# A change to a kernel

A Trainium2 kernel in raw Bass. Each change is traced through the code before it is run; then its result is given, and at the end why.

## The inputs

From the reference program:

~~~python
kernel_name = 'mk_decoder_postln_d1_seqx_r8_9a57c4'
~~~

The reference program's inputs, by name, type and shape:

~~~text
x: float32 [2, 256, 512]
ctx_4096: float32 [2, 512, 512]
L0_attn_ln_w: float32 [512]
L0_attn_ln_b: float32 [512]
L0_attn_Wq: float32 [512, 512]
L0_attn_Wk: float32 [128, 512]
L0_attn_Wv: float32 [128, 512]
L0_attn_Wo: float32 [512, 512]
L0_xattn_x1_scale: float32 [1]
L0_xattn_x1_zp: float32 [1]
L0_xattn_x2_scale: float32 [1]
L0_xattn_x2_zp: float32 [1]
L0_ffn_gate_qweight: int32 [64, 1376]
L0_ffn_gate_scales: float32 [4, 1376]
L0_ffn_gate_qzeros: int32 [4, 172]
L0_ffn_gate_g_idx: int32 [512]
L0_ffn_up_qweight: int32 [64, 1376]
L0_ffn_up_scales: float32 [4, 1376]
L0_ffn_up_qzeros: int32 [4, 172]
L0_ffn_up_g_idx: int32 [512]
L0_ffn_down_qweight: int32 [172, 512]
L0_ffn_down_scales: float32 [10, 512]
L0_ffn_down_qzeros: int32 [10, 64]
L0_ffn_down_g_idx: int32 [1376]
~~~

## The kernel

This version passes the check below. Parts that the changes do not touch are left out, as marked.

~~~python
from contextlib import ExitStack
import concourse.bass as bass
from concourse import mybir
F32, BF16, FP16, I32 = mybir.dt.float32, mybir.dt.bfloat16, mybir.dt.float16, mybir.dt.int32
ALU, ACT, AX = mybir.AluOpType, mybir.ActivationFunctionType, mybir.AxisListType
P = 128
B, S, D = 2, 256, 512
TILES = B * S // P
TPB = S // P
DC = D // P
HEADS, KV, DH = 32, 8, 16
REP = HEADS // KV
QKC = (HEADS + KV) * DH // P
WQ, WK, WV = 0, HEADS * DH, (HEADS + KV) * DH
WALL = (HEADS + 2 * KV) * DH
SET = 8
SETS = HEADS // SET
PAIRS = SET // 2
KROWS = 4 * DH + 2
INTER = 1376
FC = -(-INTER // P)
GU, GD = D // P, INTER // P
MAGIC = 12582912.0
QB = 127.0
LN_EPS = 1e-5
ACT_MIN = 1e-5
PIECES = [(0, 512), (512, 512), (1024, INTER - 1024)]
def fwidth(j):
    return min(P, INTER - j * P)
def down_rows(j):
    if j < 8:
        return j, 8
    if j < 10:
        return 1024 + (j - 8), 2
    return 1280, 1
def gather_units():
    return [("gu", (m, c, p)) for p in range(len(PIECES)) for m in range(2) for c in range(DC)] + \
           [("down", j) for j in range(FC)]
def post_steps(b):
    return [(k, b) for k in ("attn_max", "attn_round", "attn_T", "attn_proj", "attn_ln", "ln_T", "ctx_mm", "ctx_ln", "x2_T")]
LEAD = 6
SLOTS = B * SETS * PAIRS
DOWN_EARLY = 5
DOWN_CUTS = [(0, 4), (4, 8), (8, FC)]
def spread(steps, first, last):
    return [(first + n * (last - first) // len(steps), step) for n, step in enumerate(steps)]
def make_plan():
    plan = [("const", 0), ("wsum", 0), ("ln1", 0), ("xqT", 0), ("xqT", 1), ("wscale", 0), ("ln1", 1), ("xqT", 2), ("xqT", 3),
            ("weights", 0), ("rowscale", 0), ("rowscale", 1), ("indices", 0)]
    plan += [("qk", (b, c)) for b in range(B) for c in (QKC - 1, *range(QKC - 1))] + [("qk_end", 0)]
    plan += [("v", t) for t in range(TILES)] + [("split", 0), ("ints", 0)]
    maxima = [("max", (s, q, pair)) for s in range(B * SETS) for q in range(TPB) for pair in range(PAIRS)]
    def max_steps(first, last):
        out = []
        for kind, (s, q, pair) in maxima[first:last]:
            out.append((kind, (s, q, pair)))
            if pair == PAIRS - 1:
                out.append(("max_end", (s, q)))
                if q == TPB - 1:
                    out.append(("maxT", s))
        return out
    extra = {z: [] for z in range(SLOTS + 1)}
    gather = gather_units()
    gu, down = gather[:6 * 4], gather[6 * 4:]
    half = SLOTS // B
    for z, step in spread(gu, 0, half) + spread(post_steps(0), half + 2, half + 9) + spread(down[:DOWN_EARLY], half, SLOTS):
        extra[z].append(step)
    ffn = [("ffn", (0, j)) for j in range(FC)]
    for z, step in spread(ffn[:6], half + 10, SLOTS):
        extra[z].append(step)
    ffn = ffn[6:]
    down = down[DOWN_EARLY:]
    lead = max_steps(0, 2 * LEAD)
    ctx = [("ctx_prep", (b, c)) for b in range(B) for c in range(2)]
    plan += lead[:4] + ctx[:1] + lead[4:8] + ctx[1:2] + lead[8:12] + [("onehots", 0)] + ctx[2:3] + lead[12:] + ctx[3:] + [("split_end", 0)]
    for z in range(SLOTS):
        ms = max_steps(2 * (z + LEAD), 2 * (z + LEAD) + 2)
        plan += ms[:1] + [("st", (z // 2, z % 2))] + ms[1:]
        e = list(extra[z])
        plan += e[:1]
        if z % 2 == 0 and z >= 2:
            plan += [("pv", z // 2 - 1)]
        if z % PAIRS == 1 and z > PAIRS:
            plan += [("norm", z // PAIRS - 1)]
        plan += e[1:]
        if z in (2, 3):
            plan += [("ctx_sum", z - 2)]
    plan += [("pv", SLOTS // 2 - 1), ("norm", B * SETS - 1)]
    post = post_steps(1)
    fill = ffn + down[:2] + [("down_mm", (0, 0, c)) for c in range(2)] + down[2:4] + [("down_mm", (0, 0, 2)), ("down_out", (0, 0))] + \
        [("down_mm", (0, 1, c)) for c in range(3)] + [("down_out", (0, 1))]
    fill = ffn[:] + [down[0], down[1], down[2], down[3], down[4], down[5]]
    for u in range(TPB):
        fill += [("down_mm", (0, u, c)) for c in range(3)] + [("down_out", (0, u))]
    for n, step in enumerate(post):
        k0, k1 = n * len(fill) // len(post), (n + 1) * len(fill) // len(post)
        plan += [step] + fill[k0:k1]
    plan += [("ffn", (1, j)) for j in range(FC)]
    for u in range(TPB):
        plan += [("down_mm", (1, u, c)) for c in range(3)]
    plan += [("down_out", (1, u)) for u in range(TPB)]
    return plan
def decoder_layer(nc, x, ctx, wT, woT, ln_w, ln_b, qscal, gidx, sc_all, zq_all, qg, qu, qd, cst, shifts, out):
    plan = make_plan()
    with ExitStack() as stack:
        def sb(name, shape, dt):
            return stack.enter_context(nc.sbuf_tensor(name, shape, dt))
        def sem(name):
            return stack.enter_context(nc.semaphore(name))
# ... lines 110 to 139 left out
        ctx_raw = w_gu[:, 0, 0:3, :].rearrange("p c n -> p (c n)")[:, 0:B * DC * D].rearrange(
            "p (b c n) -> p b c n", b=B, c=DC)
        qk_halves = w_up_flat[:, 0:(QKC + 1) * 2 * S // 2].bitcast(FP16).rearrange(
            "p (c a t) -> p c a t", a=2, c=QKC + 1)
        packed = [w_gu[:, m, DC - 1, :].bitcast(I32) for m in range(2)]
        packed_down = sb("packed_down", [P, 3, D], I32)
# ... lines 146 to 156 left out
        ones = sb("ones", [P, P], F32)
        ones16 = sb("ones16", [P, P], BF16)
        rowcode = sb("rowcode", [P, 3, P], F32)
        gix = sb("gix", [P, 19], I32)
# ... lines 161 to 171 left out
        recip = sb("recip", [P, 2, 2, PAIRS], F32)
        scal = sb("scal", [P, 4], F32)
        gate_act = trig
        diag = probs_flat[:, 0:TILES * P].rearrange("p (u t) -> p u t", u=TILES)
        w_abs = probs_flat[:, DC * D:2 * DC * D].rearrange("p (c n) -> p c n", c=DC)
        def tmp16(u):
            return tmp[:, u, 0, 0:D // 2].bitcast(BF16)
        magic = small[:, 0:1]
        half_neg = small[:, 1:2]
        top, mid = small[:, 2:3], small[:, 3:4]
        inv_n = small[:, 4:8]
        wsum = small[:, 8:12]
# ... lines 184 to 186 left out
        inv_s = small[:, 24:26]
# ... lines 188 to 190 left out
        st_bank = stack.enter_context(nc.psum_tensor("st_bank", [P, 4, 512], F32))
        dve_bank = [stack.enter_context(nc.psum_tensor(f"dve_bank{i}", [P, 512], F32)) for i in range(2)]
        pv_bank = stack.enter_context(nc.psum_tensor("pv_bank", [P, 512], F32))
        act_bank = stack.enter_context(nc.psum_tensor("act_bank", [P, 512], F32))
        in_x, in_w, in_wo, in_gb, in_cst, in_s = [sem(f"in_x{b}") for b in range(B)], sem("in_w"), sem("in_wo"), sem("in_gb"), sem("in_cst"), sem("in_s")
        in_ctx, in_q, in_sc, in_qd, in_trig = [sem(f"in_ctx{b}") for b in range(B)], sem("in_q"), sem("in_sc"), sem("in_qd"), sem("in_trig")
# ... lines 197 to 201 left out
        abank_full, abank_done = sem("abank_full"), sem("abank_done")
        wsum_ready, wscale_ready, w_scaled = sem("wsum_ready"), sem("wscale_ready"), sem("w_scaled")
        w_ready = sem("w_ready")
        const_ready = sem("const_ready")
# ... lines 206 to 212 left out
        ctx_step, ctx_ready = sem("ctx_step"), sem("ctx_ready")
# ... lines 214 to 228 left out
        scratch = nc.dram_tensor("qk_scratch", [B, QKC + 1, P, 2, S], FP16, kind="Internal").ap()
# ... lines 230 to 232 left out
        for kind, i in plan:
# ... lines 234 to 236 left out
        def wait_taken(eng, item):
            eng.wait_ge(pair_free[item % 2], item // 2 + 1)
        def wait_exp(eng, n, part):
            wait_taken(eng, st_items["st", (n, part)])
        block = stack.enter_context(nc.Block())
        taken = {}
        n = 0
        for kind, i in plan:
            for item in {"xqT": [i], "v": [i], "onehots": range(3), "maxT": [i], "attn_T": range(TPB),
                         "ln_T": range(TPB), "x2_T": range(TPB)}.get(kind, ()):
                n += 1
                taken[kind, i, item] = n
        def unit_size(unit):
            kind, i = unit
            return (P, PIECES[i[2]][1]) if kind == "gu" else (fwidth(i), D)
        class Ring:
            def __init__(self, slots):
                self.n, self.slots = 0, slots
            def fill(self, eng, free):
                if self.n >= self.slots:
                    eng.wait_ge(free, self.n - self.slots + 1)
                self.n += 1
                return (self.n - 1) % self.slots
            def take(self, eng, full):
                self.n += 1
                eng.wait_ge(full, self.n)
                return (self.n - 1) % self.slots
        class Pairs:
            def __init__(self):
                self.n = 0
            def fill(self, pe):
                if self.n >= 2:
                    pe.wait_ge(pair_free[self.n % 2], self.n // 2)
                self.n += 1
                return (self.n - 1) % 2
            def take(self, eng=None):
                self.n += 1
                if eng is not None:
                    eng.wait_ge(pair_full, self.n)
                return (self.n - 1) % 2
        @block.sync
        def _(sp):
            xt = x.rearrange("b (u p) d -> p (b u) d", p=P)
            sp.dma_start(state[:, 0:TPB, :], xt[:, 0:TPB, :]).then_inc(in_x[0], 16)
            sp.dma_start(gb[:, 0, :], ln_w.partition_broadcast(P)).then_inc(in_gb, 16)
            sp.dma_start(gb[:, 1, :], ln_b.partition_broadcast(P)).then_inc(in_gb, 16)
            sp.dma_start(ident[:, :], cst[:, 0:P]).then_inc(in_cst, 16)
            sp.dma_start(w_raw, wT).then_inc(in_w, 16)
            sp.dma_start(state[:, TPB:, :], xt[:, TPB:, :]).then_inc(in_x[1], 16)
            sp.dma_start(wo_raw, woT).then_inc(in_wo, 16)
            sp.dma_start(trig[:, :, :], cst[:, P:P + 2 * S]).then_inc(in_trig, 16)
            sp.dma_start(scal[:, :], qscal).then_inc(in_s, 16)
            sp.dma_start(shift[:, :], shifts).then_inc(in_s, 16)
            sp.dma_start(gix[:, :], gidx).then_inc(in_s, 16)
            sp.dma_start(zq[96:P, :], zq_all).then_inc(in_sc, 16)
            sp.dma_start(rowcode[:, :, :], cst[:, P + 2 * S:4 * P + 2 * S]).then_inc(in_s, 16)
            halves = 0
            for kind, i in plan:
                if kind == "qk":
                    b, c = i
                    halves += 1
                    sp.wait_ge(halves_ready, halves)
                    n = 2 if c == QKC - 1 else 1
                    sp.dma_start(scratch[b, c:c + n].rearrange("c p a t -> p c (a t)"),
                                 qk_halves[:, c:c + n, :, :].rearrange("p c a t -> p c (a t)")).then_inc(scratch_ready, 16)
                    if halves % QKC == 0:
                        sp.wait_ge(scratch_ready, 16 * halves)
                        for r, a, kc in ((0, 0, QKC - 1), (1, 0, QKC), (2, 1, QKC), (3, 1, QKC - 1)):
                            dst = qk_stack[DH * r:DH * (r + 1), b, :, :]
                            src = scratch[b, :, :, a, :].rearrange("c (j d) t -> d (c j) t", d=DH)
                            sp.dma_start(dst[:, 0:HEADS, :], src[:, 0:HEADS, :]).then_inc(stack_ready[b], 16)
                            sp.dma_start(dst[:, HEADS:, :], src[:, kc * KV:(kc + 1) * KV, :]).then_inc(stack_ready[b], 16)
                if kind == "weights":
                    for b in range(B):
                        sp.dma_start(ctx_raw[:, b, :, :], ctx[:, b, :, :]).then_inc(in_ctx[b], 16)
                if kind == "rowscale" and i == B - 1:
                    sp.wait_ge(w_ready, 2)
                    sp.dma_start(s_f32[0:96, :], sc_all).then_inc(in_sc, 16)
                    sp.dma_start(packed[0], qg).then_inc(in_q, 16)
                    sp.dma_start(packed[1], qu).then_inc(in_q, 16)
                    sp.dma_start(packed_down[:, :, :], qd).then_inc(in_qd, 16)
                if kind == "maxT":
                    s = i
                    sp.wait_ge(abank_done, taken["maxT", s, s])
                    b, h0 = s // SETS, SET * (s % SETS)
                    for a in range(2):
                        sp.dma_start(qk_stack[4 * DH + a:4 * DH + a + 1, b, h0:h0 + SET, :],
                                     maxT[SET * a:SET * (a + 1), s % 2, :]).then_inc(m_stacked[s % 2], 16)
                if kind == "down_out":
                    b, u = i
                    t = TPB * b + u
                    sp.wait_ge(out_ready, t + 1)
                    sp.dma_start(out.rearrange("b (u p) d -> p (b u) d", p=P)[:, t, :],
                                 state[:, t, :]).then_inc(stored, 16)
            sp.wait_ge(stored, 16 * TILES)
        @block.tensor
        def _(pe):
            ring, aring, pairs = Ring(2), Ring(1), Pairs()
            rows = [0]
            def transpose_rows(k):
                rows[0] += 1
                pe.wait_ge(rowq_ready, rows[0])
                aring.fill(pe, abank_done)
                dst = act_bank[:, 0:D // 2].bitcast(BF16)
                src = tmp16(k)
                for c in range(DC):
                    last = pe.transpose(dst[:, c * P:(c + 1) * P], src[:, c * P:(c + 1) * P], ident16[:, :])
                last.then_inc(abank_full, 1)
            for kind, i in plan:
                if kind == "wscale":
                    pe.wait_ge(wsum_ready, 4)
                    k = ring.fill(pe, bank_free)
                    pe.matmul(dve_bank[k][:, 0:4], ones[:, :], wsum, start=True, stop=True).then_inc(bank_full, 1)
                if kind == "xqT":
                    if i == 0:
                        pe.wait_ge(const_ready, 1)
                    transpose_rows(i % TPB)
                if kind == "rowscale":
                    b = i
                    pe.wait_ge(diag_ready, b + 1)
                    k = ring.fill(pe, bank_free)
                    for u in range(TPB):
                        last = pe.matmul(dve_bank[k][:, u * P:(u + 1) * P], ones[:, :], diag[:, TPB * b + u, :], start=True, stop=True)
                    last.then_inc(bank_full, 1)
                if kind == "qk":
                    b, c = i
                    pe.wait_ge(w_ready, 1)
                    pe.wait_ge(abank_done, taken["xqT", TPB * b + TPB - 1, TPB * b + TPB - 1])
                    k = ring.fill(pe, bank_free)
                    for a, w in enumerate((w_q, w_swap)):
                        for kc in range(DC):
# ... lines 368 to 370 left out
                if kind == "v":
                    aring.fill(pe, abank_done)
                    for kc in range(DC):
                        last = pe.matmul(act_bank[:, 0:P], rowT[:, kc, i * P:(i + 1) * P], w_q[:, kc, WV:WALL],
                                         start=(kc == 0), stop=(kc == DC - 1))
                    last.then_inc(abank_full, 1)
                if kind == "ctx_sum":
                    pe.wait_ge(ctx_ready, 2 * (i + 1))
                    k = ring.fill(pe, bank_free)
                    for kc in range(DC):
                        last = pe.matmul(dve_bank[k][:, :], ones16[:, :], ctx_q[:, i, kc, :],
                                         start=(kc == 0), stop=(kc == DC - 1))
                    last.then_inc(bank_full, 1)
                if kind == "onehots":
                    pe.wait_ge(onehotT_ready, 1)
                    for n0 in range(0, 19, 8):
                        aring.fill(pe, abank_done)
                        n1 = min(19, n0 + 8)
                        dst = act_bank[:, :].bitcast(BF16)
                        for n in range(n0, n1):
                            last = pe.transpose(dst[:, (n - n0) * P:(n - n0 + 1) * P], onehotT[:, n, :], ident16[:, :])
                        last.then_inc(abank_full, 1)
                if kind == "max":
                    s, q, pair = i
                    b, h0 = s // SETS, SET * (s % SETS)
                    if i == (SETS * b, 0, 0):
                        pe.wait_ge(stack_ready[b], 16 * 8)
                    k = ring.fill(pe, bank_free)
                    for e in range(2):
                        h = h0 + 2 * pair + e
                        last = pe.matmul(dve_bank[k][:, e * S:(e + 1) * S], qk_stack[0:4 * DH, b, h, q * P:(q + 1) * P],
                                         qk_stack[0:4 * DH, b, HEADS + h // REP, :], start=True, stop=True)
                    last.then_inc(bank_full, 1)
                if kind == "maxT":
                    pe.wait_ge(m_ready, TPB * (i + 1))
                    aring.fill(pe, abank_done)
                    dst = act_bank[:, :].bitcast(FP16)
                    for q in range(TPB):
                        last = pe.transpose(dst[0:2 * SET, q * P:(q + 1) * P],
                                            mhalf[:, q, :, :].rearrange("p a h -> p (a h)"), identh[:, :])
                    last.then_inc(abank_full, 1)
                if kind in ("gu", "down"):
                    if kind == "gu":
                        m, c, piece = i
                        n0, nn = PIECES[piece]
                        col, kk = DC * m + c, P
                        if i == (0, 0, 0):
                            pe.wait_ge(abank_done, taken["onehots", 0, 2])
                            pe.wait_ge(srows_ready, 1)
                            pe.wait_ge(z_ready, 1)
                    else:
                        n0, nn, col, kk = 0, D, 2 * DC + i, fwidth(i)
                    zeros, scales = s_rows[96:P, n0:n0 + nn], s_rows[0:96, n0:n0 + nn]
                    if kind == "down":
                        zeros, scales = (s_rows[rows_, 0:8 * P].rearrange("p (v i) -> p v i", i=P)[:, :, 0:D // 8]
                                         for rows_ in (slice(96, P), slice(0, 96)))
                    n = units.index((kind, i))
                    a = pairs.fill(pe)
                    pe.matmul(st_bank[0:kk, 2 * a, 0:nn], onehot[96:P, col, 0:kk], zeros,
                              start=True, stop=False, tile_position=(96, 0))
                    pe.matmul(st_bank[0:kk, 2 * a + 1, 0:nn], onehot[0:96, col, 0:kk], scales, start=True, stop=True)
                    pe.wait_ge(nib_ready, n + 1)
                    pe.matmul(st_bank[0:kk, 2 * a, 0:nn], ident16[0:kk, 0:kk], nib16[0:kk, n % 2, 0:nn],
                              start=False, stop=True).then_inc(pair_full, 1)
                if kind == "st":
                    n, part = i
                    s, kc = n // TPB, n % TPB
                    b, h0 = s // SETS, SET * (s % SETS)
                    if kc == 0 and part == 0:
                        pe.wait_ge(m_stacked[s % 2], 32 * (s // 2 + 1))
                    a = pairs.fill(pe)
                    for e in range(2):
                        h = h0 + 2 * (2 * part + e)
                        last = pe.matmul(st_bank[:, 2 * a + e, :], qk_stack[0:KROWS, b, HEADS + h // REP, kc * P:(kc + 1) * P],
                                         qk_stack[0:KROWS, b, h:h + 2, :], start=True, stop=True)
                    last.then_inc(pair_full, 1)
                if kind == "pv":
# ... lines 448 to 450 left out
                    if n == 0:
                        pe.wait_ge(abank_done, taken["v", TILES - 1, TILES - 1])
                    if kc == 0 and s >= 1:
                        pe.wait_ge(oT_ready, s)
# ... lines 455 to 474 left out
                if kind == "attn_proj":
                    for u in range(TPB):
                        t = TPB * i + u
                        pe.wait_ge(w_ready, 2)
                        pe.wait_ge(abank_done, taken["attn_T", i, u])
                        k = ring.fill(pe, bank_free)
                        for kc in range(DC):
# ... lines 482 to 487 left out
                if kind == "ctx_mm":
                    for u in range(TPB):
                        t = TPB * i + u
                        pe.wait_ge(abank_done, taken["ln_T", i, u])
                        k = ring.fill(pe, bank_free)
                        for kc in range(DC):
                            last = pe.matmul(dve_bank[k][:, 0:1], rowT[:, kc, t * P:(t + 1) * P], ones16[:, 0:1],
                                             start=(kc == 0), stop=(kc == DC - 1))
                        last.then_inc(bank_full, 1)
# ... lines 497 to 500 left out
                        last.then_inc(bank_full, 1)
                if kind == "x2_T":
                    for u in range(TPB):
                        t = TPB * i + u
                        pe.wait_ge(x2_ready, t + 1)
                        aring.fill(pe, abank_done)
                        for c in range(DC):
                            last = pe.transpose(act_bank[:, c * P:(c + 1) * P], state[:, t, c::DC], ident[:, :])
                        last.then_inc(abank_full, 1)
                if kind == "ffn":
                    b, j = i
                    if j == 0:
                        pe.wait_ge(abank_done, taken["x2_T", b, TPB - 1])
                    if j % 4 == 0:
                        pe.wait_ge(wgu_ready, 2 * DC * (j // 4 + 1))
# ... lines 516 to 522 left out
                if kind == "down_mm":
# ... lines 524 to 529 left out
                    if cut == 0 and b == 0:
                        if u == 0:
                            pe.wait_ge(oT_ready, B * SETS)
                        else:
                            pe.wait_ge(down_free, u)
                    if cut == 0 and b > 0:
                        down_k = ring.fill(pe, bank_free)
                    bank = dve_bank[down_k] if b > 0 else pv_bank
                    for j in range(j0, j1):
                        w = fwidth(j)
                        last = pe.matmul(bank[:, :], hT[0:w, j, u * P:(u + 1) * P], w_down[j][0:w, :],
                                         start=(j == 0), stop=(j == FC - 1))
                    if j1 == FC:
                        last.then_inc(bank_full if b > 0 else down_full, 1)
        @block.scalar
        def _(act):
            aring, pairs = Ring(1), Pairs()
            counts = {"norm": 0}
            def scale_rows(src):
                for u in range(TPB):
                    counts["norm"] += 1
                    act.wait_ge(norm_ready, counts["norm"])
                    act.activation(tmp[:, u, 1, :], src(u), ACT.Copy, scale=amax[:, u, 2:3]).then_inc(scaled_ready, 1)
            def evacuate_rows(t):
                aring.take(act, abank_full)
                act.activation(rowT[:, :, t * P:(t + 1) * P],
                               act_bank[:, 0:D // 2].bitcast(BF16).rearrange("p (c t) -> p c t", c=DC),
                               ACT.Copy).then_inc(abank_done, 1)
            def cast(n):
                kk, nn = unit_size(units[n])
                act.wait_ge(unpacked, n + 1)
                if n >= 2:
                    wait_taken(act, st_items[units[n - 2]])
                act.activation(nib16[0:kk, n % 2, 0:nn], nibbles[0:kk, n % 2, 0:nn], ACT.Copy).then_inc(nib_ready, 1)
            for kind, i in plan:
# ... lines 565 to 572 left out
                if kind == "wscale":
                    act.wait_ge(wscale_ready, 1)
                    for n, (a, e) in enumerate(((WQ, WK), (WK, WV), (WV, WALL))):
                        last = act.activation(w_raw[:, :, a:e], w_raw[:, :, a:e], ACT.Copy, scale=wscale[:, n:n + 1])
                    last.then_inc(w_scaled, 1)
                    act.activation(wo_raw, wo_raw, ACT.Copy, scale=wscale[:, 3:4]).then_inc(w_scaled, 1)
                if kind == "ln1":
                    scale_rows(lambda u: tmp[:, u, 0, :])
                if kind == "xqT":
                    evacuate_rows(i)
                if kind == "qk":
                    b, c = i
                    n = qk_steps.index(i)
                    act.wait_ge(turned_ready, n + 1)
                    if b >= 1:
                        act.wait_ge(scratch_ready, 16 * QKC * b)
                    if c == QKC - 1:
                        act.activation(qk_halves[:, c + 1, 1, :], tmp[:, n % 2, 1, 0:S], ACT.Copy)
                    act.activation(qk_halves[:, c, 0, :], tmp[:, n % 2, 1, 0:S], ACT.Copy).then_inc(high_ready, 1)
                if kind == "v":
                    aring.take(act, abank_full)
                    act.wait_ge(vscale_ready, i // TPB + 1)
                    act.wait_ge(v_cleared, 1)
                    act.activation(v_rows[:, i, :, 0:DH], act_bank[:, 0:P].rearrange("p (g d) -> p g d", g=KV),
                                   ACT.Copy, scale=row_s[:, i, 1:2]).then_inc(abank_done, 1)
                if kind == "ctx_prep":
                    b, part = i
                    raw, quantised = (m[:, b, 2 * part:2 * part + 2, :] for m in (ctx_raw, ctx_q))
                    act.wait_ge(in_ctx[b], 16)
                    n = 3 * (2 * b + part)
                    act.wait_ge(const_ready, 2)
                    act.activation(raw, raw, ACT.Relu, scale=inv_s[:, 1:2], bias=scal[:, 3:4]).then_inc(ctx_step, 1)
                    act.wait_ge(ctx_step, n + 1)
                    act.activation(raw, raw, ACT.Identity, bias=magic).then_inc(ctx_step, 1)
                    act.wait_ge(ctx_step, n + 2)
                    act.activation(raw, raw, ACT.Relu, scale=-1.0, bias=top).then_inc(ctx_step, 1)
                    act.wait_ge(ctx_step, n + 3)
                    act.activation(quantised, raw, ACT.Identity, scale=-1.0, bias=mid).then_inc(ctx_ready, 1)
                if kind == "onehots":
                    for n0 in range(0, 19, 8):
                        aring.take(act, abank_full)
                        n1 = min(19, n0 + 8)
                        act.activation(onehot[:, n0:n1, :],
                                       act_bank[:, :].bitcast(BF16).rearrange("p (k r) -> p k r", r=P)[:, 0:n1 - n0, :],
                                       ACT.Copy).then_inc(abank_done, 1)
                if kind == "split":
                    act.wait_ge(in_sc, 32)
                    act.activation(s_rows[0:32, :], s_f32[0:32, :], ACT.Copy).then_inc(s_split, 1)
                    act.activation(s_part[0:96, :], s_f32[0:96, :], ACT.Copy).then_inc(s_split, 1)
                if kind == "split_end":
                    act.wait_ge(s_rest_ready, 1)
                    act.activation(s_rows[32:64, :], s_rest[32:64, :], ACT.Copy).then_inc(s_split, 1)
                    act.activation(s_part[64:96, :], s_rest[64:96, :], ACT.Copy).then_inc(s_split, 1)
                    cast(0)
                if kind in ("gu", "down"):
                    n = units.index((kind, i))
                    kk, nn = unit_size(units[n])
                    a = pairs.take(act)
                    act.activation(nib16[0:kk, n % 2, 0:nn], st_bank[0:kk, 2 * a, 0:nn], ACT.Copy).then_inc(centred_ready, 1)
                    if n + 1 < len(units):
                        cast(n + 1)
                if kind == "maxT":
                    s = i
                    aring.take(act, abank_full)
                    if s >= 2:
                        act.wait_ge(m_stacked[s % 2], 32 * (s // 2))
                    act.activation(maxT[:, s % 2, :], act_bank[0:2 * SET, 0:S // 2].bitcast(FP16), ACT.Copy).then_inc(abank_done, 1)
                if kind == "st":
                    n, part = i
                    if n >= 2 and part == 0:
                        act.wait_ge(probs_used, n - 1)
                    a = pairs.take(act)
                    act.activation(probs[:, n % 2, part * 4 * S:(part + 1) * 4 * S],
                                   st_bank[:, 2 * a:2 * a + 2, :].rearrange("p a n -> p (a n)"),
                                   ACT.Exp).then_inc(pair_free[a], 1)
# ... lines 648 to 655 left out
                if kind in ("attn_T", "ln_T"):
                    for u in range(TPB):
                        evacuate_rows(TPB * i + u)
                if kind == "x2_T":
                    for u in range(TPB):
                        t = TPB * i + u
                        aring.take(act, abank_full)
                        act.activation(x2T[:, :, t * P:(t + 1) * P],
                                       act_bank[:, :].rearrange("p (c t) -> p c t", c=DC), ACT.Copy).then_inc(abank_done, 1)
                if kind == "ffn":
                    b, j = i
# ... lines 667 to 671 left out
                    act.activation(gate_act[0:w, n % 2, :], st_bank[0:w, 2 * a, 0:S], ACT.Tanh,
                                   scale=0.5).then_inc(tanh_ready, 1)
        @block.gpsimd
        def _(pool):
            n = 0
            steps = [0]
            def done(ins):
                steps[0] += 1
                ins.then_inc(pool_step, 1)
                pool.wait_ge(pool_step, steps[0])
            done(pool.memset(v_rows[:, :, :, :], 0.0))
            done(pool.memset(qk_stack[4 * DH:KROWS, :, HEADS:, :], -1.0))
            pool.memset(v_rows[:, :, :, DH:DH + 1], 1.0).then_inc(v_cleared, 1)
            pool.wait_ge(v_cleared, 1)
            pool.wait_ge(const_ready, 1)
            for kind, i in plan:
                if kind in ("ln1", "attn_proj", "ctx_mm") or (kind == "down_out"):
                    for u in range(1 if kind == "down_out" else TPB):
                        u = i[1] if kind == "down_out" else u
                        n += 1
                        pool.wait_ge(var_ready, n)
                        pool.tensor_tensor(rstd[:, u:u + 1], mv[:, u, 2:3], half_neg, ALU.pow).then_inc(rstd_ready, 1)
                        pool.wait_ge(rstd_ready, n)
                if kind == "indices":
                    pool.wait_ge(in_s, 64)
                    f = gixf
                    done(pool.tensor_copy(f[:, 0, :], gix[:, :]))
                    gu_cols, d_cols = slice(0, 2 * DC), slice(2 * DC, 19)
                    for cols, g in ((gu_cols, GU), (d_cols, GD)):
                        done(pool.tensor_scalar(f[:, 1, cols], f[:, 0, cols], 0.0, float(g), ALU.is_lt, ALU.mult))
                    done(pool.tensor_tensor(f[:, 2, :], f[:, 0, :], f[:, 1, :], ALU.add))
                    for cols, g in ((gu_cols, GU), (d_cols, GD)):
                        done(pool.tensor_scalar(f[:, 0, cols], f[:, 2, cols], 0.0, float(g - 1), ALU.max, ALU.min))
                    for k in range(19):
                        done(pool.tensor_scalar(onehotT[:, k, :], rowcode[:, 0 if k < DC else 1 if k < 2 * DC else 2, :],
                                                f[:, 0, k:k + 1], None, ALU.is_equal))
                    pool.sem_inc(onehotT_ready, 1)
                if kind == "split":
                    pool.wait_ge(s_split, 2)
                    pool.tensor_tensor(s_rest[0:96, :], s_f32[0:96, :], s_part[0:96, :], ALU.subtract).then_inc(s_rest_ready, 1)
                    pool.wait_ge(s_rest_ready, 1)
                if kind == "ints":
                    pool.wait_ge(z_ints_ready, 1)
                    z = z_int[96:P, :, :]
                    for dst, src in ((s_rows[96:P, 0:1024].rearrange("p (v i) -> p v i", v=8), z[:, :, 0:128]),
                                     (s_rows[96:P, 1024:1280].rearrange("p (c i r) -> p r c i", c=2, r=4),
                                      z[:, :, 128:160].rearrange("p (r c) i -> p r c i", c=2)),
                                     (s_rows[96:P, 1280:INTER].rearrange("p (i v) -> p v i", v=8), z[:, :, 160:172])):
                        done(pool.tensor_scalar(dst, src, -1.0, -1.0, ALU.mult, ALU.add))
                    pool.sem_inc(z_ready, 1)
                if kind == "split_end":
                    pool.wait_ge(s_split, 4)
                    pool.tensor_tensor(s_rows[64:96, :], s_rest[64:96, :], s_part[64:96, :], ALU.subtract).then_inc(srows_ready, 1)
                    pool.wait_ge(srows_ready, 1)
        @block.vector
        def _(dve):
            ring = Ring(2)
            steps, lns, scaled = [0], [0], [0]
            def link(*instructions):
                for ins in instructions:
                    steps[0] += 1
                    ins.then_inc(dve_step, 1)
                dve.wait_ge(dve_step, steps[0])
            def statistics(tiles):
                link(*[dve.bn_stats(stats[:, t % TPB, 0:6], state[:, t, :]) for t in tiles])
                link(*[dve.bn_aggr(mv[:, t % TPB, 0:2], stats[:, t % TPB, 0:6]) for t in tiles])
                for t in tiles:
                    dve.tensor_scalar(mv[:, t % TPB, 2:3], mv[:, t % TPB, 1:2], LN_EPS, None, ALU.add).then_inc(var_ready, 1)
                lns[0] += len(tiles)
            def normalise(tiles):
                dve.wait_ge(rstd_ready, lns[0])
                link(*[dve.tensor_scalar(state[:, t, :], state[:, t, :], mv[:, t % TPB, 0:1], rstd[:, t % TPB:t % TPB + 1],
                                         ALU.subtract, ALU.mult) for t in tiles])
            def unpack(n):
                kind, i = units[n]
                kk, nn = unit_size(units[n])
                if kind == "gu":
                    m, c, piece = i
                    n0 = PIECES[piece][0]
                    src, amount = packed[m][:, n0:n0 + nn], 4 * c
                else:
                    part = 0 if i < 8 else 1 if i < 10 else 2
                    src, amount = packed_down[0:kk, part, :], 4 * (i - (0, 8, 10)[part])
                dve.tensor_scalar(nibbles[0:kk, n % 2, 0:nn], src, amount, 15, ALU.logical_shift_right,
                                  ALU.bitwise_and).then_inc(unpacked, 1)
            def quantise_rows(tiles, src):
                link(*[dve.tensor_reduce(amax[:, u, 0:1], src(u), AX.X, ALU.max, apply_absolute_value=True) for u in range(TPB)])
                link(*[dve.tensor_scalar(row_s[:, t, 0:1], amax[:, u, 0:1], ACT_MIN, 1.0 / QB, ALU.max, ALU.mult)
                       for u, t in enumerate(tiles)])
            for kind, i in plan:
# ... lines 762 to 769 left out
                if kind == "wscale":
# ... lines 771 to 782 left out
                    dve.scalar_tensor_tensor(out=ss_off12, in0=ss_off1, scalar=float(D), in1=off2,
                                             op0=ALU.mult, op1=ALU.mult).then_inc(const_ready, 1)
                if kind == "weights":
                    for b in range(B):
# ... lines 787 to 799 left out
                if kind == "ln1":
# ... lines 801 to 805 left out
                    if b >= 1:
                        dve.wait_ge(abank_done, taken["xqT", TPB * b - 1, TPB * b - 1])
                    link(*[dve.scalar_tensor_tensor(out=tmp[:, u, 1, :], in0=state[:, t, :], scalar=mv[:, u, 0:1],
                                                    in1=gb[:, 0, :], op0=ALU.subtract, op1=ALU.mult)
# ... lines 810 to 823 left out
                if kind == "rowscale":
# ... lines 825 to 829 left out
                    dve.sem_inc(bank_free, 1)
                if kind in ("qk", "qk_end"):
                    n = qk_steps.index(i) if kind == "qk" else len(qk_steps)
                    if kind == "qk":
                        b, c = i
                        k = ring.take(dve, bank_full)
                        fold = k_fold if c == QKC - 1 else wmean[:, 0:1]
                        rot = tmp[:, n % 2, 0, :]
                        dve.scalar_tensor_tensor(out=rot, in0=dve_bank[k][:, :], scalar=fold,
                                                 in1=trig_s[:, b, :, :].rearrange("p a t -> p (a t)"),
                                                 op0=ALU.mult, op1=ALU.mult).then_inc(bank_free, 1)
                    if n >= 1:
                        _, c = qk_steps[n - 1]
                        dve.wait_ge(high_ready, n)
                        low = [dve.tensor_tensor(qk_halves[:, c, 1, :], tmp[:, (n - 1) % 2, 1, 0:S], qk_halves[:, c, 0, :],
                                                 ALU.subtract)]
                        if c == QKC - 1:
                            low.append(dve.tensor_tensor(qk_halves[:, c + 1, 0, :], tmp[:, (n - 1) % 2, 1, 0:S],
                                                         qk_halves[:, c, 0, :], ALU.subtract))
                        for ins in low[:-1]:
                            link(ins)
                        low[-1].then_inc(halves_ready, 1)
                    if kind == "qk":
                        dve.wait_ge(bank_free, ring.n)
                        if n >= 2:
                            dve.wait_ge(halves_ready, n - 1)
                        dve.tensor_tensor(tmp[:, n % 2, 1, 0:S], rot[:, 0:S], rot[:, S:2 * S], ALU.add).then_inc(turned_ready, 1)
                if kind == "ctx_sum":
                    b = i
                    if b == 0:
                        dve.wait_ge(halves_ready, len(qk_steps))
                    k = ring.take(dve, bank_full)
                    dve.tensor_scalar(corr[:, b, :], dve_bank[k][:, :], ss_off1, ss_off12, ALU.mult, ALU.add).then_inc(bank_free, 1)
                if kind == "ints":
                    dve.wait_ge(in_sc, 32)
                    link(*[dve.tensor_scalar(z_int[96:P, j, :], zq[96:P, :], 4 * j, 15, ALU.logical_shift_right,
                                             ALU.bitwise_and) for j in range(8)])
                    dve.sem_inc(z_ints_ready, 1)
                    dve.wait_ge(in_q, 32)
                    dve.wait_ge(in_qd, 16)
                    link(*[dve.tensor_scalar(packed[m], packed[m], shift[:, 0:1], None, ALU.logical_shift_right) for m in range(2)],
                         dve.tensor_scalar(packed_down[:, 1, :], packed_down[:, 1, :], shift[:, 1:2], None, ALU.logical_shift_right),
                         dve.tensor_scalar(packed_down[:, 2, :], packed_down[:, 2, :], shift[:, 2:3], None, ALU.logical_shift_right))
                if kind == "split_end":
                    unpack(0)
                    unpack(1)
                    dve.wait_ge(scratch_ready, 16 * QKC * B)
                    dve.wait_ge(ctx_ready, 2 * B)
                    dve.wait_ge(abank_done, taken["onehots", 0, 2])
                if kind == "max":
                    s, q, pair = i
                    k = ring.take(dve, bank_full)
                    dve.tensor_reduce(mrow[:, q, 0, 2 * pair:2 * pair + 2],
                                      dve_bank[k][:, :].rearrange("p (e k) -> p e k", e=2), AX.X, ALU.max).then_inc(bank_free, 1)
                if kind == "max_end":
                    s, q = i
                    dve.wait_ge(bank_free, ring.n)
                    if s >= 1:
                        dve.wait_ge(abank_done, taken["maxT", s - 1, s - 1])
                    link(dve.tensor_copy(mhalf[:, q, 0, :], mrow[:, q, 0, :]))
                    dve.tensor_tensor(mhalf[:, q, 1, :], mrow[:, q, 0, :], mhalf[:, q, 0, :], ALU.subtract).then_inc(m_ready, 1)
                    dve.wait_ge(m_ready, TPB * s + q + 1)
                if kind in ("gu", "down"):
                    n = units.index((kind, i))
                    kk, nn = unit_size(units[n])
                    if kind == "gu":
                        m, c, piece = i
                        dst = w_gu[:, m, c, PIECES[piece][0]:PIECES[piece][0] + nn]
                    else:
                        dst = w_down[i][0:kk, :]
                    if kind == "down" and i == DOWN_EARLY:
                        wait_exp(dve, SLOTS // 2 - 1, 0)
                        wait_exp(dve, SLOTS // 2 - 1, 1)
                    item = st_items[kind, i]
                    a = item % 2
                    dve.wait_ge(centred_ready, n + 1)
                    link(dve.tensor_tensor(dst, nib16[0:kk, n % 2, 0:nn], st_bank[0:kk, 2 * a + 1, 0:nn], ALU.mult))
                    dve.sem_inc(pair_free[a], 1)
                    dve.sem_inc(wgu_ready if kind == "gu" else wd_ready, 1)
                    if n + 2 < len(units):
                        unpack(n + 2)
                if kind == "norm":
                    s = i
                    b, h0 = s // SETS, SET * (s % SETS)
                    k = ring.take(dve, bank_full)
                    o = dve_bank[k][:, :].rearrange("p (q e r d) -> p q e r d", q=TPB, e=2, r=PAIRS)
                    link(*[dve.reciprocal(recip[:, q, :, :], o[:, q, :, :, DH]) for q in range(TPB)])
                    pieces = []
                    for q in range(TPB):
# ... lines 919 to 944 left out
                if kind == "attn_ln":
                    tiles = range(TPB * b, TPB * b + TPB)
                    normalise(tiles)
                    link(*[dve.tensor_scalar(tmp[:, u, 1, :], state[:, t, :], inv_s[:, 0:1], scal[:, 1:2], ALU.mult, ALU.add)
                           for u, t in enumerate(tiles)])
                    link(*[dve.tensor_scalar(tmp[:, u, 1, :], tmp[:, u, 1, :], 0.0, 255.0, ALU.max, ALU.min) for u in range(TPB)])
# ... lines 951 to 983 left out
                if kind == "down_out":
                    b, u = i
                    t = TPB * b + u
                    if b == 0:
                        dve.wait_ge(down_full, u + 1)
                        src, freed = pv_bank, down_free
                    else:
                        src, freed = dve_bank[ring.take(dve, bank_full)], bank_free
                    row = state[:, t, :].rearrange("p (i v) -> p v i", v=8)
                    dve.tensor_tensor(row, row, src[:, :].rearrange("p (v i) -> p v i", v=8), ALU.add).then_inc(freed, 1)
                    dve.wait_ge(freed, u + 1 if b == 0 else ring.n)
                    statistics([t])
                    normalise([t])
                    dve.sem_inc(out_ready, 1)
def kernel(**inputs):
# ... lines 999 to 1002 left out
    def pack(m):
        return np.ascontiguousarray(m.reshape(-1, P, m.shape[1]).transpose(1, 0, 2))
    part = np.arange(P)
# ... lines 1006 to 1057 left out
    args = [nc.dram_tensor(n, v.shape, mybir.dt.from_np(v.dtype), kind="ExternalInput").ap() for n, v in arrays.items()]
    out = nc.dram_tensor("out", (B, S, D), F32, kind="ExternalOutput").ap()
# ... lines 1060 to 1063 left out
~~~

## The check

Each version is built for the chip and then run in the instruction-level simulator with its race detector on. The run must end, and the outputs must be finite and agree with the reference within bounds. A version can fail by a data race, a semaphore race, a deadlock, NaN or inf, wrong values, a read of memory that it has not written, or a refusal by the build. The simulator fills memory that was never written with NaN and refuses most reads of bytes that still belong to an earlier tile. The race detector takes semaphore waits and drains, with what follows from them, as order. Queue order serves between TensorE's matmuls and transposes, except in the row-tile case below; on another engine it does not order a compute instruction's write after an earlier compute instruction's read, whatever the distance. It also counts as data races, when nothing orders them, two engines on one PSUM bank and 32-partition quadrant, reads included; two matmuls from different row tiles of one tiling mode into one bank and quadrant; and two Pool instructions in which different Q7 cores both read or both write the same 16 partitions, the cores being counted from each operand's start partition. A wait on an engine's compute instruction covers its earlier compute instructions. Most reads of SBUF or PSUM bytes last written under another tensor's name are refused, padding included.

## Change 1, to the kernel above

~~~diff
--- before.py
+++ after.py
@@ -34,7 +34,7 @@
         return 1024 + (j - 8), 2
     return 1280, 1
 def gather_units():
-    return [("gu", (m, c, p)) for p in range(len(PIECES)) for m in range(2) for c in range(DC)] + \
+    return [("gu", (m, c, p)) for p in range(len(PIECES)) for m in (1, 0) for c in range(DC)] + \
            [("down", j) for j in range(FC)]
 def post_steps(b):
     return [(k, b) for k in ("attn_max", "attn_round", "attn_T", "attn_proj", "attn_ln", "ln_T", "ctx_mm", "ctx_ln", "x2_T")]
@@ -44,10 +44,19 @@
 DOWN_CUTS = [(0, 4), (4, 8), (8, FC)]
 def spread(steps, first, last):
     return [(first + n * (last - first) // len(steps), step) for n, step in enumerate(steps)]
+def W(n):
+    return [("warm", n)] if n else []
 def make_plan():
     plan = [("const", 0), ("wsum", 0), ("ln1", 0), ("xqT", 0), ("xqT", 1), ("wscale", 0), ("ln1", 1), ("xqT", 2), ("xqT", 3),
             ("weights", 0), ("rowscale", 0), ("rowscale", 1), ("indices", 0)]
-    plan += [("qk", (b, c)) for b in range(B) for c in (QKC - 1, *range(QKC - 1))] + [("qk_end", 0)]
+    ctx = [("ctx_op", (b, part, k)) for b in range(B) for part in range(2) for k in range(4)]
+    for b in range(B):
+        for c in (QKC - 1, *range(QKC - 1)):
+            plan += [("qk", (b, c))]
+            if (b, c) != (0, QKC - 1):
+                plan += ctx[:1]
+                ctx = ctx[1:]
+    plan += [("qk_end", 0)]
     plan += [("v", t) for t in range(TILES)] + [("split", 0), ("ints", 0)]
     maxima = [("max", (s, q, pair)) for s in range(B * SETS) for q in range(TPB) for pair in range(PAIRS)]
     def max_steps(first, last):
@@ -71,8 +80,8 @@
     ffn = ffn[6:]
     down = down[DOWN_EARLY:]
     lead = max_steps(0, 2 * LEAD)
-    ctx = [("ctx_prep", (b, c)) for b in range(B) for c in range(2)]
-    plan += lead[:4] + ctx[:1] + lead[4:8] + ctx[1:2] + lead[8:12] + [("onehots", 0)] + ctx[2:3] + lead[12:] + ctx[3:] + [("split_end", 0)]
+    plan += lead[:3] + [("onehots", 0)] + lead[3:6] + [("split_end", 0)] + lead[6:9] + ctx[:1] + lead[9:12] + ctx[1:2] + lead[12:] + ctx[2:3]
+    ctx = ctx[3:]
     for z in range(SLOTS):
         ms = max_steps(2 * (z + LEAD), 2 * (z + LEAD) + 2)
         plan += ms[:1] + [("st", (z // 2, z % 2))] + ms[1:]
@@ -83,8 +92,11 @@
         if z % PAIRS == 1 and z > PAIRS:
             plan += [("norm", z // PAIRS - 1)]
         plan += e[1:]
-        if z in (2, 3):
-            plan += [("ctx_sum", z - 2)]
+        if z < 2:
+            plan += ctx[:2]
+            ctx = ctx[2:]
+        if z in (8, 9):
+            plan += [("ctx_sum", z - 8)]
     plan += [("pv", SLOTS // 2 - 1), ("norm", B * SETS - 1)]
     post = post_steps(1)
     fill = ffn + down[:2] + [("down_mm", (0, 0, c)) for c in range(2)] + down[2:4] + [("down_mm", (0, 0, 2)), ("down_out", (0, 0))] + \
@@ -343,6 +355,10 @@
                     last = pe.transpose(dst[:, c * P:(c + 1) * P], src[:, c * P:(c + 1) * P], ident16[:, :])
                 last.then_inc(abank_full, 1)
             for kind, i in plan:
+                if kind == "warm":
+                    pe.wait_ge(abank_done, aring.n)
+                    for _ in range(i):
+                        pe.matmul(act_bank[:, 0:P], ones16[:, :], ones16[:, :], start=True, stop=True)
                 if kind == "wscale":
                     pe.wait_ge(wsum_ready, 4)
                     k = ring.fill(pe, bank_free)
@@ -414,7 +430,7 @@
                         m, c, piece = i
                         n0, nn = PIECES[piece]
                         col, kk = DC * m + c, P
-                        if i == (0, 0, 0):
+                        if i == (1, 0, 0):
                             pe.wait_ge(abank_done, taken["onehots", 0, 2])
                             pe.wait_ge(srows_ready, 1)
                             pe.wait_ge(z_ready, 1)
@@ -595,19 +611,22 @@
                     act.wait_ge(v_cleared, 1)
                     act.activation(v_rows[:, i, :, 0:DH], act_bank[:, 0:P].rearrange("p (g d) -> p g d", g=KV),
                                    ACT.Copy, scale=row_s[:, i, 1:2]).then_inc(abank_done, 1)
-                if kind == "ctx_prep":
-                    b, part = i
+                if kind == "ctx_op":
+                    b, part, k = i
                     raw, quantised = (m[:, b, 2 * part:2 * part + 2, :] for m in (ctx_raw, ctx_q))
-                    act.wait_ge(in_ctx[b], 16)
-                    n = 3 * (2 * b + part)
-                    act.wait_ge(const_ready, 2)
-                    act.activation(raw, raw, ACT.Relu, scale=inv_s[:, 1:2], bias=scal[:, 3:4]).then_inc(ctx_step, 1)
-                    act.wait_ge(ctx_step, n + 1)
-                    act.activation(raw, raw, ACT.Identity, bias=magic).then_inc(ctx_step, 1)
-                    act.wait_ge(ctx_step, n + 2)
-                    act.activation(raw, raw, ACT.Relu, scale=-1.0, bias=top).then_inc(ctx_step, 1)
-                    act.wait_ge(ctx_step, n + 3)
-                    act.activation(quantised, raw, ACT.Identity, scale=-1.0, bias=mid).then_inc(ctx_ready, 1)
+                    if k == 0:
+                        act.wait_ge(in_ctx[b], 16)
+                        act.wait_ge(const_ready, 2)
+                    else:
+                        act.wait_ge(ctx_step, 3 * (2 * b + part) + k)
+                    if k == 0:
+                        act.activation(raw, raw, ACT.Relu, scale=inv_s[:, 1:2], bias=scal[:, 3:4]).then_inc(ctx_step, 1)
+                    if k == 1:
+                        act.activation(raw, raw, ACT.Identity, bias=magic).then_inc(ctx_step, 1)
+                    if k == 2:
+                        act.activation(raw, raw, ACT.Relu, scale=-1.0, bias=top).then_inc(ctx_step, 1)
+                    if k == 3:
+                        act.activation(quantised, raw, ACT.Identity, scale=-1.0, bias=mid).then_inc(ctx_ready, 1)
                 if kind == "onehots":
                     for n0 in range(0, 19, 8):
                         aring.take(act, abank_full)
@@ -874,7 +893,6 @@
                     unpack(0)
                     unpack(1)
                     dve.wait_ge(scratch_ready, 16 * QKC * B)
-                    dve.wait_ge(ctx_ready, 2 * B)
                     dve.wait_ge(abank_done, taken["onehots", 0, 2])
                 if kind == "max":
                     s, q, pair = i
@@ -894,6 +912,8 @@
                     kk, nn = unit_size(units[n])
                     if kind == "gu":
                         m, c, piece = i
+                        if i == (0, 0, 0):
+                            dve.wait_ge(ctx_ready, 2 * B)
                         dst = w_gu[:, m, c, PIECES[piece][0]:PIECES[piece][0] + nn]
                     else:
                         dst = w_down[i][0:kk, :]
~~~

### Trace

1. The diff, in order.
- `gather_units`: m runs (1, 0). Touches the order of writes to `w_gu`, of reads from `packed`, and `units`.
- `W(n)`: a helper. No printed plan line calls it.
- qk part of the plan: `ctx_op` steps between qk steps. Touches `ctx_raw`, `ctx_q`, `ctx_step`, `ctx_ready`.
- lead part: new places for `onehots`, `split_end` and three `ctx_op`.
- slot loop: two `ctx_op` at z=0 and at z=1; `ctx_sum` at z=8, 9 instead of 2, 3. Touches `dve_bank`, `corr`.
- PE: a `warm` branch; the first-unit test is now (1,0,0).
- ACT: `ctx_prep` is split into four k.
- DVE: `ctx_ready` wait leaves `split_end` and appears at gu (0,0,0).

2. Count of the ctx steps. B*2*4 = 16. QKC = 40*16/128 = 5, so there are 10 qk steps and 9 of them carry one op. 7 remain. The lead takes `ctx[:1]`, `ctx[1:2]`, `ctx[2:3]`, then `ctx = ctx[3:]` leaves 4. z=0 takes 2, z=1 takes 2. All 16 are placed once, in order.

3. Lead partition. `max_steps(0, 12)` gives indices 0-3 max, 4 max_end, 5-8 max, 9 max_end, 10 maxT 0, 11-14 max, 15 max_end. The slices [:3], [3:6], [6:9], [9:12], [12:] cover each once. `onehots` now comes before maxT 0. `taken` is counted from the plan, and PE and ACT both walk the plan for `act_bank`, so the numbers follow. Closed.

4. Do the split ACT ops keep their chain? Old waits were n+1, n+2, n+3 with n = 3*(2b+part). The new one is `act.wait_ge(ctx_step, 3 * (2 * b + part) + k)`. First part: 1, 2, 3; last part (1,1): 10, 11, 12. Each part raises `ctx_step` three times and `ctx_ready` once, on one engine. No other printed line raises either, so no different increment can satisfy a wait.

5. Are the inputs there at the earlier time? `ctx_raw` is filled by DMAs at `weights`, and k=0 waits `in_ctx[b]` at 16 and `const_ready` at 2. `const_ready` 2 comes after `ss_off12`, in a wscale branch that precedes qk in the plan. Where `inv_s` is written and where DVE waits for `scal` are in left-out lines; this branch keeps the same wait as before.

6. Does in-place work on `ctx_raw` clash with qk data? `ctx_raw` is `w_gu[:, 0, 0:3, :]` flattened, 4096 of 3*1376 = 4128 elements. `packed[0]` is c=3, from 4128 on: disjoint. `qk_halves` takes 6*512/2 = 1536 words of `w_up_flat`; its name and size suggest the m=1 half, but its definition is left out. The ctx DMA into `ctx_raw` was already issued before qk, so in-flight qk data cannot share these bytes without a clash in the old version as well.

7. New first writes go to m=1. The first unit at z=0 writes `w_gu[:, 1, 0, 0:512]`, which may be `qk_halves` bytes. DVE in `split_end` still waits `scratch_ready` at 16*5*2 = 160, the full total of all ten stores, so partial counts of concurrent DMAs cannot meet it. A possible overlap with `onehotT` is covered by the retained wait on `taken["onehots", 0, 2]`.

8. Is `packed[1]` read before it is destroyed? Unit 3 is (1,3,0), which writes c=3 columns 0:512. Unpacks of (1,0..3,0) have indices 0..3 and all precede it, since unpack(n+2) runs after unit n: unpack 3 runs after unit 1. (1,0,1) is unit 8 and reads columns 512:1024, untouched. Unit 7 is (0,3,0) and likewise writes only columns 0:512 of `packed[0]`. The last piece behaves alike. The shift in `ints` is linked before.

9. Does a gu write reach `ctx_raw` early? Positions are n*16//24: units 0,1 at z=0, 2 at z=1, 3,4 at z=2. Unit 4 is (0,0,0). DVE waits `ctx_ready` at 4 just before its multiply, and later m=0 writes follow on DVE. In `split_end` only `nibbles` is written, and it was written before the removed wait in the old code too. The removed wait also covered earlier ACT work, but every unit still waits `centred_ready`, whose ACT instruction follows cast(0) and the ACT work before it.

10. Can that wait hang? ACT reaches op 16 at z=1, before anything of z=2. Its needs at z=0 and 1 include `pair_full`, unpacked tiles, and DVE output from earlier plan positions. DVE at unit 4 has already passed these. No cycle appears.

11. `split_end` is earlier: cast(0) waits `unpacked` 1, which DVE gives in the same step. Pool waits `s_split` 4, and ACT waits `s_rest_ready`, already issued at `split`. PE waits `srows_ready`, `z_ready` and the onehots count under (1,0,0), now the first unit, so all three remain in front of the gathers.

12. `ctx_sum` at z=8, 9: PE and DVE both meet it in plan order, so the `dve_bank` rings agree, with norm(1) ahead of it at z=9 on both sides. `corr` is first needed by `ctx_mm` of batch 0, after slot 18. It formerly had to survive from z=2 to then, so no intervening writer used those bytes. Its write at z=8 stays ahead of the read.

13. `ctx_q`: it is written from the fourth op on, at the fifth qk step, and read by `ctx_sum` at z=8 and z=9. Its allocation is in left-out lines. If it shared bytes with `w_q`, or with something written from z=3 to z=9, that would race. In `w_up_flat` the room between 1536 words and `packed[1]` at 4128 is 2592 words against 2048 for a bf16 `ctx_q`; nothing printed places it there. No printed line shows an overlap, so this stays an open risk.

14. `wgu_ready`: ffn waits 8 per piece, and each piece still has 8 units before the next. `st_items` depends on positions, not m. The `warm` branch never runs. Shapes and arithmetic are unchanged.

15. Forecast: the printed lines give no fault. The riskiest new access is the DVE write of (0,0,0) over `ctx_raw`, closed by `dve.wait_ge(ctx_ready, 2 * B)`. The remaining doubt is the hidden placement of `ctx_q` with its longer life. A pass is expected.

Verdict before the run: it passes the check (chance of passing: 75 in 100).

### Result

The version passed the check.

## Why change 1 passed

A near version failed with a data race:

~~~text
PsumBankConflict: PSUM bank conflict (core 0): Activation READ(act_bank) and the earlier PE WRITE(act_bank) both use PSUM bank 7, partitions 0-31, and nothing orders them: the earlier instruction is PE instruction #213 and engine Activation is only synchronized with PE instructions through #194.
Prior Instruction I-442 :  PE Matmult out=[dt.float32@act_bank_set+384:[[512, 128], [1, 128]]] in=[dt.bfloat16@ones16_set:[[128, 128], [1, 128]], dt.bfloat16@ones16_set:[[128, 128], [1, 128]]] start_tensor_calc=True stop_tensor_calc=True tile_size=(128, 128) tile_position=(0, 0) 
[cut]
~~~

From that version to this one (the hunks that bear on the fault; one other is left out):

~~~diff
--- before.py
+++ after.py
@@ -35,5 +35,5 @@
     return 1280, 1
 def gather_units():
-    return [("gu", (m, c, p)) for p in range(len(PIECES)) for m in range(2) for c in range(DC)] + \
+    return [("gu", (m, c, p)) for p in range(len(PIECES)) for m in (1, 0) for c in range(DC)] + \
            [("down", j) for j in range(FC)]
 def post_steps(b):
@@ -81,18 +81,19 @@
     down = down[DOWN_EARLY:]
     lead = max_steps(0, 2 * LEAD)
-    plan += lead[:3] + [("onehots", 0)] + lead[3:6] + [("split_end", 0)] + lead[6:]
+    plan += lead[:3] + [("onehots", 0)] + lead[3:6] + [("split_end", 0)] + lead[6:9] + ctx[:1] + lead[9:12] + ctx[1:2] + lead[12:] + ctx[2:3]
+    ctx = ctx[3:]
     for z in range(SLOTS):
         ms = max_steps(2 * (z + LEAD), 2 * (z + LEAD) + 2)
-        plan += ms[:1] + [("st", (z // 2, z % 2))] + W(3) + ms[1:] + W(2)
+        plan += ms[:1] + [("st", (z // 2, z % 2))] + ms[1:]
         e = list(extra[z])
-        plan += e[:1] + W(2)
+        plan += e[:1]
         if z % 2 == 0 and z >= 2:
             plan += [("pv", z // 2 - 1)]
         if z % PAIRS == 1 and z > PAIRS:
             plan += [("norm", z // PAIRS - 1)]
-        plan += e[1:] + W(2)
-        if z < 7:
-            plan += ctx[:1]
-            ctx = ctx[1:]
+        plan += e[1:]
+        if z < 2:
+            plan += ctx[:2]
+            ctx = ctx[2:]
         if z in (8, 9):
             plan += [("ctx_sum", z - 8)]
@@ -344,5 +345,5 @@
         def _(pe):
             ring, aring, pairs = Ring(2), Ring(1), Pairs()
-            rows, wide = [0], [False]
+            rows = [0]
             def transpose_rows(k):
                 rows[0] += 1
@@ -356,11 +357,7 @@
             for kind, i in plan:
                 if kind == "warm":
-                    if wide[0]:
-                        pe.wait_ge(abank_done, aring.n)
-                        wide[0] = False
+                    pe.wait_ge(abank_done, aring.n)
                     for _ in range(i):
-                        pe.matmul(act_bank[:, 384:512], ones16[:, :], ones16[:, :], start=True, stop=True)
-                if kind in ("onehots", "x2_T"):
-                    wide[0] = True
+                        pe.matmul(act_bank[:, 0:P], ones16[:, :], ones16[:, :], start=True, stop=True)
                 if kind == "wscale":
                     pe.wait_ge(wsum_ready, 4)
@@ -916,4 +913,6 @@
                     if kind == "gu":
                         m, c, piece = i
+                        if i == (0, 0, 0):
+                            dve.wait_ge(ctx_ready, 2 * B)
                         dst = w_gu[:, m, c, PIECES[piece][0]:PIECES[piece][0] + nn]
                     else:
~~~

In the near version `W(3)` and `W(2)` put warm matmuls in the slot loop, writing `act_bank[:, 384:512]`. PE waited on `abank_done` only when `wide[0]` was set, by `onehots` or `x2_T`. After `maxT`, PE could therefore write that bank while ACT still evacuated its first columns.

The message names a warm matmul, I-442, with `ones16` operands and its output at offset 384 of `act_bank`. The ACT read is likely the `maxT` copy for s=1, whose step at z=1 is followed directly by `W(2)`. Disjoint columns do not help. The rule comes from the check and the Trainium skill's PSUM page: two engines need order per bank and 32-partition quadrant, by semaphore, not by address.

Here no plan line calls `W`, so no warm matmul is emitted. The branch would also wait with `pe.wait_ge(abank_done, aring.n)`. That wait inside the branch was not run.

The other fragile place is `ctx_raw`, which lies in the m=0 half. With `for m in (1, 0)`, unit (0,0,0) is unit 4 at z=2, after the last `ctx_op` at z=1, and `dve.wait_ge(ctx_ready, 2 * B)` guards its write. The near version wrote that unit at z=0 with context steps running to z=6 and no such wait. Its write of unit (0,2,0) at z=1, over batch 1 of `ctx_raw`, looks like a second race there, but its message does not report it.

On a chip. No chip run of this version is shown, and a pass in the simulator leaves that open.

The trace in hindsight. The forecast was right. Steps 9 and 14 decide it: step 9 places unit 4 at z=2 behind `ctx_ready` at 4, and step 14 says the `warm` branch never runs, which removes the near version's conflict. Step 14 gives that one sentence and does not examine the bank. Steps 5, 6, 7, 12 and 13 leaned partly on left-out lines: the `inv_s` write, the definition of `w_up_flat`, a possible `onehotT` overlap, and the places of `corr` and `ctx_q`. The pass settles, for the simulator, that the earlier and longer life of `ctx_q` and the moved `corr` write meet no clash.

To carry over. When filler matmuls share a PSUM bank with a pipeline, check that the plan emits them and that a wait covers every earlier reader of that bank and quadrant, even at other columns. When work moves past a removed wait, find the first write over its buffer in the new order.
